# A change to a kernel

A Trainium2 kernel in raw Bass. Each change is traced through the code before it is run; then its result is given, and at the end why.

## The inputs

The reference program's inputs, by name, type and shape:

~~~text
L0_attn_a_x_in: float32 [8, 512, 128]
L0_attn_a_W_in: float32 [128, 256]
L0_attn_a_W_x: float32 [128, 160]
L0_attn_a_W_dt: float32 [128, 128]
L0_attn_a_b_dt: float32 [128]
L0_attn_a_A_log: float32 [128, 16]
L0_attn_a_D_param: float32 [128]
L0_attn_a_W_out: float32 [128, 128]
L0_attn_a_ln_g: float32 [128]
L0_attn_a_ln_b: float32 [128]
L0_attn_b_Wq: float32 [128, 128]
L0_attn_b_Wk: float32 [128, 128]
L0_attn_b_Wv: float32 [128, 128]
L0_attn_b_Wo: float32 [128, 128]
L0_attn_b_bo: float32 [128]
L0_ffn_w_gate: float32 [352, 128]
L0_ffn_w_up: float32 [352, 128]
L0_ffn_w_down: float32 [128, 352]
L1_attn_a_Wq: float32 [128, 1024]
L1_attn_a_Wk: float32 [128, 1024]
L1_attn_a_Wv: float32 [128, 1024]
L1_attn_a_Wo: float32 [1024, 128]
L1_attn_a_Wf: float32 [128, 16]
L1_attn_a_bf: float32 [16]
L1_attn_a_Wg: float32 [128, 1024]
L1_attn_a_qnw: float32 [1024]
L1_attn_a_knw: float32 [1024]
L1_attn_a_onw: float32 [64]
L1_attn_a_kconv_w: float32 [1024, 4]
L1_attn_a_vconv_w: float32 [1024, 4]
L1_attn_b_qkv_w: float32 [384, 128]
L1_attn_b_qkv_b: float32 [384]
L1_attn_b_out_w: float32 [128, 128]
L1_attn_b_out_b: float32 [128]
L1_ffn_weight: float32 [128, 128]
~~~

## The kernel

This version passes the check below. Parts that the changes do not touch are left out, as marked.

~~~python
from collections import namedtuple
from contextlib import ExitStack
import concourse.bass as bass
from concourse import mybir
F32 = mybir.dt.float32
BF16 = mybir.dt.bfloat16
I32 = mybir.dt.int32
ALU = mybir.AluOpType
ACT = mybir.ActivationFunctionType
AX_X = mybir.AxisListType.X
P = 128
D = 128
B = 8
T = 512
NT = T // P
N_STATE = 16
FF = 352
FQ = 16
FB = FF // FQ
KF = 3
HEADS_A = 16
DH_A = 64
GA = HEADS_A // 2
TAPS = 4
WIN = 2
# ... lines 26 to 28 left out
DH_B = D // HEADS_B
ROPE_ROWS = len(ROPE_ORDER) * DH_B
LATE = 2
# ... lines 32 to 38 stand in the diff
EXP_MASK = 0x7F800000
STEP = 2.0 ** 22
ROUND = 1.5 * STEP
ABOVE = 1.0 + 2.0 ** -21
# ... lines 43 to 60 left out
    def sb(self, name, shape, dt=F32):
        return self.stack.enter_context(self.nc.sbuf_tensor(f"{self.name}_{name}", shape, dt))
    def ps(self, name, shape, dt=F32):
        return self.stack.enter_context(self.nc.psum_tensor(f"{self.name}_ps_{name}", shape, dt))
    def sems(self, names):
        found = {n: self.nc.alloc_semaphore(f"{self.name}_{n}") for n in names.split()}
        self.used += found.values()
        return named(**found)
# ... lines 69 to 79 left out
def pipeline_pairs(engine, step, number=B):
# ... lines 81 to 120 left out
                def widen(k):
                    pe.wait_ge(s.fine, k + 1)
                    pe.wait_ge(s.kept, B)
                    pe.wait_ge(s.sq, B)
                    for j in range(HALF):
                        rows = slice(32 * j, 32 * j + 32)
                        pe.matmul(wide[HALF * k + j][:, :], w.rowsel[rows, :], fine[k][rows, :], start=True, stop=True).then_inc(s.wide, 1)
# ... lines 128 to 183 left out
def prepare_weights(nc, w, X):
    with Stage(nc, "prep") as st:
        nblk = (2 * KF * P + FF) // FQ
        raw = st.sb("raw", [P, nblk, FQ])
        amax = st.sb("amax", [P, nblk])
        scale = st.sb("scale", [P, nblk])
        inv = st.sb("inv", [P, nblk])
        xn = st.sb("xn", [P, nblk, FQ])
        above = st.sb("above", [P, nblk])
        mag = st.sb("mag", [P, nblk, FQ])
        q = st.sb("q", [P, nblk, FQ])
        prod = [st.ps(f"prod{k}", [P, P]) for k in range(2)]
        bias_ps = st.ps("bias", [P, 1])
        tr = [st.ps(f"tr{k}", [P, 512]) for k in range(3)]
        s = st.sems("zero load x step quant prod copied tr trc act")
        with st.block() as block:
# ... lines 200 to 214 left out
            def _(dve):
# ... lines 216 to 220 left out
                    dve.wait_ge(s.step, n)
# ... lines 222 to 228 stand in the diff
                step(dve.tensor_reduce(amax[:, :], raw[:, :, :], AX_X, ALU.max, apply_absolute_value=True))
                step(dve.tensor_scalar(scale[:, :], amax[:, :], 1.0 / 6.0, 1e-12, ALU.mult, ALU.max))
                step(dve.tensor_scalar(above[:, :], amax[:, :], ABOVE / 6.0, ABOVE * 1e-12, ALU.mult, ALU.max))
# ... lines 232 to 279 left out
def ssm_stages(nc, w, X, XN):
    with Stage(nc, "ssm") as outer:
# ... lines 282 to 402 left out
        with Stage(nc, "scan") as st:
            PAIRS = N_STATE // 2
# ... lines 405 to 508 left out
                    def gate(m):
                        pool.wait_ge(s.ysum, m + 1)
                        pool.tensor_tensor(DX[:, m, :], DX[:, m, :], SZ[:, m, :], ALU.mult).then_inc(s.gated, 1)
# ... lines 512 to 535 left out
                    def widen(k):
                        pe.wait_ge(s.fine, k + 1)
                        for j in range(HALF):
                            rows = slice(32 * j, 32 * j + 32)
                            pe.matmul(wide[HALF * k + j][:, :], w.rowgain[rows, :], fine[k][rows, :], start=True, stop=True).then_inc(s.wide, 1)
# ... lines 541 to 573 left out
def ffn0_stages(nc, w, X):
    XB = P // FQ
    PAIRS = B // 2
    def widen(t, n):
        return t.rearrange("p (n o) -> p n o", o=1).broadcast_to([P, t.shape[1], n])
    with Stage(nc, "ffn") as outer:
        XQ = outer.sb("xq", [P, B, T])
        with Stage(nc, "fx") as st:
            TOK = 2 * NT
            NB = TOK * XB
            RING = 3
# ... lines 585 to 588 left out
            amax, normed, above, inv, both = (st.sb(n, [P, PAIRS, NB]) for n in ("amax", "normed", "above", "inv", "both"))
            size, mag, tot, q, xq = ([st.sb(f"{n}{k}", [P, NB, FQ]) for k in range(2)] for n in ("size", "mag", "tot", "q", "xq"))
            s = st.sems("cent sq lnv rough var v1 v2 rstd amax normed above inv both xn size mag tot q xq back out")
            with st.block() as block:
# ... lines 593 to 628 left out
                    def sizes(k):
                        act.wait_ge(s.xn, k + 1)
                        act.wait_ge(s.mag, max(k - 1, 0))
                        act.wait_ge(s.tot, max(k - 1, 0))
                        act.activation(size[k % 2][:, :, :], cps[(PAIRS + k) % RING][:, :, :], ACT.Abs, scale=STEP).then_inc(s.size, 1)
# ... lines 634 to 652 left out
                    def maxima(k):
                        dve.wait_ge(s.sq, TOK * (k + 1))
                        dve.tensor_reduce(amax[:, k, :], cps[k % RING][:, :, :], AX_X, ALU.max, apply_absolute_value=True).then_inc(s.amax, 1)
                    def tokens(t):
                        return t[:, :, :].rearrange("p k (t a) -> p (k t) a", t=TOK)
# ... lines 658 to 678 left out
                    def scaled(k):
                        xn = cps[(PAIRS + k) % RING][:, :, :]
                        dve.wait_ge(s.both, 1)
                        dve.wait_ge(s.cent, PAIRS + k + 1)
                        dve.tensor_tensor(xn, xn, widen(both[:, k, :], FQ), ALU.mult).then_inc(s.xn, 1)
                    def total(k):
                        dve.wait_ge(s.size, k + 1)
                        dve.wait_ge(s.q, max(k - 1, 0))
                        dve.tensor_scalar(mag[k % 2][:, :, :], size[k % 2][:, :, :], ROUND, None, ALU.max).then_inc(s.mag, 1)
                        dve.wait_ge(s.mag, k + 1)
                        dve.tensor_tensor(tot[k % 2][:, :, :], mag[k % 2][:, :, :], cps[(PAIRS + k) % RING][:, :, :], ALU.add).then_inc(s.tot, 1)
# ... lines 690 to 699 left out
                def _(pool):
                    for k in range(PAIRS):
                        pool.wait_ge(s.tot, k + 1)
                        pool.wait_ge(s.xq, max(k - 1, 0))
                        pool.tensor_tensor(q[k % 2][:, :, :], tot[k % 2][:, :, :], mag[k % 2][:, :, :], ALU.subtract).then_inc(s.q, 1)
                        pool.wait_ge(s.q, k + 1)
                        pool.wait_ge(s.back, max(2 * k - 2, 0))
# ... lines 707 to 858 stand in the diff
        uT = st.sb("uT", [P, T])
        V = st.sb("v", [P, NT, P + 1])
        AT = [st.sb(f"at{k}", [P, T - k * P]) for k in range(NT)]
# ... lines 862 to 864 left out
        ups, vps = st.ps("u", [P, T]), st.ps("v", [P, NT, P])
        aps = [st.ps(f"a{k}", [P, T]) for k in range(2)]
        yps = [st.ps(f"y{k}", [P, P + 1]) for k in range(2)]
        tps = st.ps("t", [P, T])
        s = st.sems("ones xc u v uc vc a ac mask y rs ri yt t x")
        with st.block() as block:
            def turn(pe, i, t):
                pe.wait_ge(s.yt, NT * i + t + 1)
                pe.wait_ge(s.x, i)
                pe.transpose(tps[:, t * P:(t + 1) * P], YT[t % 2][:, :], w.ident[:, :]).then_inc(s.t, 1)
# ... lines 875 to 936 left out
def norm_ffn1_stage(nc, w, X, out=None):
    HALF = B // 2
    with Stage(nc, "sf") as st:
# ... lines 940 to 947 left out
        with st.block() as block:
# ... lines 949 to 959 left out
                def widen(k):
                    pe.wait_ge(s.fine, k + 1)
                    pe.wait_ge(s.scaled, HALF * k)
                    for j in range(HALF):
                        rows = slice(32 * j, 32 * j + 32)
                        m = pe.matmul(rps[j][:, :], w.rowsel[rows, :], fine[k][rows, :], start=True, stop=True)
                    m.then_inc(s.wide, 1)
# ... lines 967 to 1037 left out
            if out is not None:
                @block.sync
                def _(sp):
                    for b in range(0, B, 2):
                        sp.wait_ge(s.x, b + 2)
# ... lines 1043 to 1048 stand in the diff
        held = named(
# ... lines 1050 to 1058 stand in the diff
        NC, CR, MHL = held.nc, held.cr, held.mhl
        s = st.sems("ones zero made f ab e ln mn ng cum hi r1 mid r2 lo put")
        with st.block() as block:
            @block.sync
            def _(sp):
                sp.dma_start(held.vec[:, :, :], w.vecg_dram.rearrange("g p c -> p g c")).then_inc(held.loaded, 16)
# ... lines 1065 to 1070 stand in the diff
                sp.dma_start(ncum_rows, NC[:, :, :]).then_inc(held.stored, 16)
# ... lines 1072 to 1087 left out
            def _(dve):
# ... lines 1089 to 1107 left out
                dve.wait_ge(s.hi, 1)
                dve.tensor_tensor(r1[:, :], cum[:, :], NC[:, 0, :], ALU.subtract).then_inc(s.r1, 1)
                dve.wait_ge(s.r1, 1)
                dve.tensor_copy(NC[:, 1, :], r1[:, :]).then_inc(s.mid, 1)
                dve.wait_ge(s.mid, 1)
# ... lines 1113 to 1124 stand in the diff
    CUT = T // FOLD
    ENDING = U // WIN + 2
    rows_dram = nc.dram_tensor("rms_rows", (U // WIN + 4, 96, CUT), F32, kind="Internal").ap()
    roots_dram = rows_dram.rearrange("j (r s) c -> j r (s c)", s=FOLD)
    def real(u):
        return 0 <= u < U
    def seen(u, each=1):
        return each * min(max(u, 0), U)
# ... lines 1133 to 1139 left out
    with Stage(nc, "fu") as st:
        wp, wo, vec = held.wp, held.wo, held.vec
# ... lines 1142 to 1152 left out
        DS = st.sb("ds", [P, 2, T - P])
        RB, RO = st.sb("rb", [P, 2, T]), [st.sb(f"ro{k}", [P, T]) for k in range(2)]
        QN = [st.sb(f"qn{k}", [P, T]) for k in range(3)]
        KN = [st.sb(f"kn{k}", [P, T]) for k in range(3)]
        QM = [st.sb(f"qm{k}", [P, T], BF16) for k in range(2)]
# ... lines 1158 to 1164 stand in the diff
        VAR, ROOT, STEP1, STEP2 = (st.sb(n, [96, CUT]) for n in ("var", "root", "step1", "step2"))
        R = [st.sb(f"r{k}", [96, CUT]) for k in range(2)]
# ... lines 1167 to 1175 stand in the diff
            return 1 if a % 2 == 1 and a < AHEAD - NEAR else 0
# ... lines 1177 to 1205 left out
        with st.block() as block:
# ... lines 1207 to 1213 stand in the diff
                        n, g = divmod(u, GA)
                        sp.wait_ge(s.sc, seen(u - 2, 3))
# ... lines 1216 to 1221 stand in the diff
                        for j in range(2):
                            for h in range(2):
                                row = ROWS * j + 2 * (u % WIN) + h
                                sp.dma_start(RB[head(h), j, :], roots_dram[u // WIN, row:row + 1, :].broadcast_to([64, T])).then_inc(s.rb, 16)
# ... lines 1226 to 1248 left out
                for k in range(3):
# ... lines 1250 to 1255 stand in the diff
                def scores(b, blocks):
                    k, q, cr = KN[b % 3], QN[b % 3], CR[b % 3]
# ... lines 1258 to 1264 left out
                    for t, at in blocks:
                        for j in range(2):
                            for h in range(2):
# ... lines 1268 to 1280 stand in the diff
                                m = pe.matmul(mps[:, h, at + t * P + 64 * j:at + t * P + 64 * j + 64], w.past2[head(h), j, :], w.eye2[head(h), 0, 0:64], start=False, stop=(j == 1 and t == blocks[-1][0]))
                    m.then_inc(s.mx, 1)
# ... lines 1283 to 1295 left out
                for i in range(-AHEAD, U + OUT + 3):
# ... lines 1297 to 1307 left out
                    if real(a):
                        n, g = divmod(a, GA)
                        pe.wait_ge(s.q2, a)
                        pe.matmul(sps[:, 0, :], wp[:, g, 0, :], XN[:, n, :], start=True, stop=True).then_inc(s.qp, 1)
                    if real(b):
                        pe.wait_ge(s.ml, b + 1)
                        for t in range(NT):
                            k = pe.transpose(mps[:, 1, :].bitcast(BF16)[:, t * P:(t + 1) * P], MHL[:, t, :, :].rearrange("p h c -> p (h c)"), w.identb[:, :])
# ... lines 1316 to 1322 stand in the diff
                    if real(e):
# ... lines 1324 to 1334 left out
                    if real(b):
                        pe.wait_ge(s.qn, b + 1)
                        pe.wait_ge(s.kn, b + 1)
                        pe.wait_ge(crs[b % 3], 32 * (b // 3 + 1))
                        pe.wait_ge(s.q2, seen(a + 1))
                        pe.wait_ge(s.sg, seen(c + 1))
                        scores(b, ((0, 0),))
# ... lines 1342 to 1348 stand in the diff
                    if real(p):
                        pe.wait_ge(s.vc, seen(f + 1))
                        pe.wait_ge(s.ex, 3 * p + 3)
                        pe.wait_ge(s.nc, p)
                        values(p)
                    if real(b):
# ... lines 1355 to 1361 stand in the diff
                        pe.wait_ge(s.q2, d + 1)
# ... lines 1363 to 1374 left out
                    if real(b):
# ... lines 1376 to 1382 stand in the diff
                act.wait_ge(held.loaded, 16 * (GA + 2))
                for i in range(-AHEAD, U + OUT + 1):
# ... lines 1385 to 1393 left out
                    def sums():
# ... lines 1395 to 1462 left out
                    if real(u):
                        act.wait_ge(s.mx, seen(u - 1, 3))
                        act.wait_ge(s.qn, u + 1)
                        act.activation(QM[u % 2][:, :], QN[u % 3][:, :], ACT.Copy).then_inc(s.qm, 1)
                        act.wait_ge(s.kn, u + 1)
# ... lines 1468 to 1473 stand in the diff
                def output(o):
                    dve.wait_ge(s.gated, o + 1)
                    dve.wait_ge(ros[o % 2], 32 * (o // 2 + 1))
                    dve.wait_ge(s.wo, o // 2)
# ... lines 1478 to 1485 left out
                def begin(i):
# ... lines 1487 to 1489 left out
                    dve.tensor_scalar(ROOT[r, :].bitcast(I32), VAR[r, :].bitcast(I32), 1, 0x7fffffff, ALU.logical_shift_right, ALU.bitwise_xor).then_inc(s.bits, 1)
                    if j >= ENDING:
                        newton(dve, j, r)
                dve.wait_ge(held.loaded, 16 * (GA + 2))
                for i in range(-AHEAD, U + 1):
                    a, e, m, b, c, o, u = i + AHEAD, i + NEAR, i + 1, i, i - OUT, i - OUT - 1, i + 2
                    q, v = windows(i - 1) if i % WIN == 1 else (None, None)
                    def tap(a, j, k, at, before, done):
                        dve.wait_ge(before, a + 1)
                        w = 3 + TAPS * k + TAPS - 1 - j
                        acc = KV[:, at, j:T]
# ... lines 1501 to 1512 stand in the diff
                        tap(a, 2, 0, place(a), s.k1, s.k2)
# ... lines 1514 to 1519 left out
                    if real(e):
                        tap(e, 1, 1, 1, s.tapv, s.v1)
                        tap(e, 2, 1, 1, s.v1, s.v2)
# ... lines 1523 to 1529 stand in the diff
                        means(v)
                    if real(a):
                        dve.wait_ge(s.thk, a + 1)
                        dve.wait_ge(s.kn, seen(a - KR + 1))
# ... lines 1534 to 1536 left out
                    if real(u):
                        dve.wait_ge(s.rb, 64 * (u + 1))
                        dve.wait_ge(s.set, 4)
                        dve.wait_ge(s.sc, seen(u - 2, 3))
                        dve.wait_ge(s.qm, seen(u - 2))
                        dve.wait_ge(s.qc, u + 1)
# ... lines 1543 to 1550 stand in the diff
# ... lines 1551 to 1610 left out
        parts = [outer.sb(n, [P, 2, B, T], BF16) for n in ("hi", "mid", "lo")]
# ... lines 1612 to 1617 left out
        for j, part in ((0, qp), (1, kp)):
# ... lines 1619 to 1627 left out
        comps, sums = st.ps("b", [P, 2, T]), st.ps("s", [P, 2, T])
        rb, rot, d1 = ([st.sb(f"{n}{k}", [P, 2, T]) for k in range(2)] for n in ("rb", "rot", "d1"))
        sq, cl, ln = (st.sb(n, [P, 2, T]) for n in ("sq", "cl", "ln"))
        s = st.sems("main comp v vc ra rb rot sq ss cl ln r un hi d1 mid lo put put0")
        def real(n):
            return 0 <= n < B
# ... lines 1634 to 1732 left out
def rope_attend(nc, w, X, XN, V, parts_dram, stack, first, parts, un):
    ROWS = ROPE_ROWS
    PAIRS = HEADS_B // 2
    GROUPS = HEADS_B // 4
    STEPS = GROUPS * NT
    U = 2 * STEPS
# ... lines 1739 to 1741 left out
    with Stage(nc, "rt") as st:
# ... lines 1743 to 1750 left out
        RING = 3
# ... lines 1752 to 1754 left out
        tps = fps[:, :].rearrange("p (t a b) -> p t a b", t=NT, a=4)
# ... lines 1756 to 1845 left out
                def turn(g):
                    pe.wait_ge(s.osb, g + 1)
                    pe.wait_ge(s.ot, g)
                    if g % GROUPS == 0:
                        pe.wait_ge(s.x, g // GROUPS)
                    for t in range(NT):
                        m = pe.transpose(tps[:, t, :, :].rearrange("p a b -> p (a b)"), osb[g % 2][:, t * P:(t + 1) * P], w.ident[:, :])
                    m.then_inc(s.t, 1)
# ... lines 1854 to 1921 left out
                def turned(n):
                    dve.wait_ge(s.t2, n + 1)
                    dve.wait_ge(s.f, n)
                    dve.tensor_copy(otc[:, :], fps[:, :]).then_inc(s.otc, 1)
                def residual(n):
                    dve.wait_ge(s.f, n + 1)
                    dve.scalar_tensor_tensor(X[:, n, :], fps[:, :], w.bias1[:, 0:1], X[:, n, :], ALU.add, ALU.add).then_inc(s.x, 1)
# ... lines 1929 to 1954 left out
def hybrid_kernel(nc, d, out, stop=99):
    Stage.opened.clear()
    with Stage(nc, "w") as st:
        X = st.sb("X", [P, B, T])
        XN = st.sb("XN", [P, B, T])
        tiles = {}
        loads = []
        def tile(name, dt=F32, dram=None):
            src = d[dram or name]
            t = st.sb(name, list(src.shape), dt)
            idx = tuple(slice(None) for _ in src.shape)
# ... lines 1966 to 1980 stand in the diff
        prepare_weights(nc, w, X)
# ... lines 1982 to 1991 left out
        lo, hi = stop if isinstance(stop, tuple) else (0, stop)
# ... lines 1993 to 1996 left out
def constants():
    import numpy as np
    bf = mybir.dt.np(BF16)
    eye = np.eye(P, dtype=np.float32)
    rows = np.where(np.arange(P) % 32 == 0, 1.0, 0.0)[:, None]
    c = {"ones_mean": np.full((P, P), 1.0 / D, np.float32), "center": (eye - 1.0 / D).astype(np.float32),
         "rowsel": (rows * np.ones((1, P))).astype(np.float32), "ident": eye, "identb": eye.astype(bf), "neg": np.full((P, P), -1.0, np.float32)}
    head, low = np.arange(P) // DH_A, np.arange(P) % DH_A
    sums, outs = np.zeros((P, WIN, 32), np.float32), np.zeros((P, WIN, 32), np.float32)
    c["seld"] = np.zeros((P, 2, WIN, 32), np.float32)
    for u in range(WIN):
        for h in range(2):
            sums[head == h, u, 2 * u + h] = 1.0 / DH_A
# ... lines 2010 to 2018 stand in the diff
    future = np.where(r[None, :] > r[:, None], -1e30, 0.0).astype(np.float32)
    c["mask2"] = np.stack([future[low], future[64 + low]], axis=1).astype(bf)
# ... lines 2021 to 2028 left out
    inv = (np.float32(1.0) / np.float32(1250.0) ** (np.arange(half, dtype=np.float32) / np.float32(half))).astype(np.float32)
# ... lines 2030 to 2043 left out
    wf = np.zeros((D, 2, 32), np.float32)
    for k in range(2):
        wf[:, k, HEADS_A * k:HEADS_A * k + HEADS_A] = i["L1_attn_a_Wf"]
    bf = np.concatenate([i["L1_attn_a_bf"]] * B)
# ... lines 2048 to 2054 left out
    cols = [i["L1_attn_a_qnw"].reshape(GA, P, 1), i["L1_attn_a_knw"].reshape(GA, P, 1), np.broadcast_to(onw[None, :, None], (GA, P, 1)),
            i["L1_attn_a_kconv_w"].reshape(GA, P, TAPS), i["L1_attn_a_vconv_w"].reshape(GA, P, TAPS)]
# ... lines 2057 to 2078 left out
~~~

## The check

Each version is built for the chip and then run in the instruction-level simulator with its race detector on. The run must end, and the outputs must be finite and agree with the reference within bounds. A version can fail by a data race, a semaphore race, a deadlock, NaN or inf, wrong values, a read of memory that it has not written, or a refusal by the build. The simulator fills memory that was never written with NaN and refuses most reads of bytes that still belong to an earlier tile.

## Change 1, to the kernel above

~~~diff
--- before.py
+++ after.py
@@ -32,7 +32,7 @@
 EXP_D, EXP_A, EXP_B, EXP_G, EXP_E, EXP_C = 9.557909280388952, -16.7478739225984, 247.29594496008946, 17499.974169242923, -28150.28595142394, 4.583029329376204e-05
 LOAD_FIRST = 16 * 4 * len(ROPE_ORDER)
 EARLY = ("vecs", "wk0", "wq0", "wv0", "wo0T", "outT", "alog", "ffnT", "ident", "center", "ones_mean", "rowsel")
-LATER = ("rowgain", "win", "wx", "wbc", "wdt", "wout", "neg", "wf", "selq", "selk", "selo", "seld", "pick", "eye2", "mask2", "past2", "identb", "qk1", "v1",
+LATER = ("rowgain", "win", "wx", "wbc", "wdt", "wout", "neg", "wf", "selq", "selk", "selo", "seld", "eye2", "mask2", "past2", "identb", "qk1", "v1",
          "bqk", "cos", "sin", "ones_dh")
 LN_EPS = 1e-5
 RMS_EPS = 1e-6
@@ -222,7 +222,7 @@
                 for k in range(2):
                     pad = (k * KF + 2) * P // FQ
                     dve.memset(raw[FF - 2 * P:P, pad:pad + P // FQ, :], 0.0).then_inc(s.zero, 1)
-                for k, v in enumerate((LN_EPS, RMS_EPS, 1.0, 10.397207708399179, -ROUND, ROUND, ABOVE * 1e-12)):
+                for k, v in enumerate((LN_EPS, RMS_EPS, 1.0, 10.397207708399179)):
                     dve.memset(w.consts[:, k:k + 1], v)
                 dve.wait_ge(s.zero, 2)
                 dve.wait_ge(s.load, 16 * 5)
@@ -707,152 +707,138 @@
                         pool.tensor_tensor(xq[k % 2][:, :, :], q[k % 2][:, :, :], widen(above[:, k, :], FQ), ALU.mult).then_inc(s.xq, 1)
                     pool.wait_ge(s.xq, PAIRS)
         with Stage(nc, "fh") as st:
-            PAIRS, LAG = NT * B // 2, 2
-            gps = st.ps("g", [P, 2, T])
-            ups = st.ps("u", [P, 2, T])
-            tps = [st.ps(f"t{k}", [P, KF, P]) for k in range(2)]
-            yps = [st.ps(f"y{k}", [P, T]) for k in range(2)]
-            gt, size, mag, tot = ([st.sb(f"{n}{k}", [P, 2, FB, FQ]) for k in range(2)] for n in ("gt", "size", "mag", "tot"))
-            h = [st.sb(f"h{k}", [P, 2, FB, FQ]) for k in range(3)]
-            q, hq = ([st.sb(f"{n}{k}", [P, FB, FQ]) for k in range(NT)] for n in ("q", "hq"))
+            G = NT * B
+            LAG = 2
+            gps = [st.ps(f"g{k}", [P, FF]) for k in range(2)]
+            ups = [st.ps(f"u{k}", [P, FB, FQ]) for k in range(4)]
+            tps = st.ps("t", [P, KF, P])
+            yps = st.ps("y", [P, T])
+            gt, q, hq = ([st.sb(f"{n}{k}", [P, FB, FQ]) for k in range(NT)] for n in ("gt", "q", "hq"))
+            size, mag, tot = ([st.sb(f"{n}{k}", [P, 2, FB, FQ]) for k in range(2)] for n in ("size", "mag", "tot"))
             amax, above, inv = ([st.sb(f"{n}{k}", [P, 2, FB]) for k in range(4)] for n in ("amax", "above", "inv"))
             HT = [st.sb(f"ht{k}", [P, KF, T]) for k in range(2)]
-            s = st.sems("g u gt h amax above inv xn size over mag tot q hq t ht y x")
-            LEAST = w.least.rearrange("p (k o) -> p k o", o=1).broadcast_to([P, 2, FB])
+            s = st.sems("g u gt h amax above inv xn size mag tot q hq t ht y x")
             flat = "p a q -> p (a q)"
-            rows = "p e a q -> p e (a q)"
-            blocks = "p e a q -> p (e a) q"
-            def real(k):
-                return 0 <= k < PAIRS
+            def real(j):
+                return 0 <= j < G
             with st.block() as block:
                 @block.tensor
                 def _(pe):
                     def tokens(j):
                         return XQ[:, j // NT, j % NT * P:(j % NT + 1) * P]
-                    def gates(k):
-                        pe.wait_ge(s.gt, k)
-                        for e in range(2):
-                            i = pe.matmul(gps[:, e, 0:FF], tokens(2 * k + e), w.gate[:, :], start=True, stop=True)
-                        i.then_inc(s.g, 1)
-                    def ups_of(k):
-                        pe.wait_ge(s.h, k)
-                        for e in range(2):
-                            i = pe.matmul(ups[:, e, 0:FF], tokens(2 * k + e), w.up[:, :], start=True, stop=True)
-                        i.then_inc(s.u, 1)
+                    def gate(j):
+                        pe.wait_ge(s.gt, max(j - 1, 0))
+                        pe.matmul(gps[j % 2][:, :], tokens(j), w.gate[:, :], start=True, stop=True).then_inc(s.g, 1)
+                    def up(j):
+                        pe.wait_ge(s.tot, max(j - 3, 0))
+                        pe.matmul(ups[j % 4][:, :, :].rearrange(flat), tokens(j), w.up[:, :], start=True, stop=True).then_inc(s.u, 1)
                     def turn(j):
                         pe.wait_ge(s.hq, j + 1)
-                        pe.wait_ge(s.ht, max(2 * j - 2, 0))
+                        pe.wait_ge(s.ht, 2 * j)
                         for c in range(KF):
                             cols = min(P, FF - c * P)
-                            i = pe.transpose(tps[j % 2][0:cols, c, :], hq[j % NT][:, c * P // FQ:(c * P + cols) // FQ, :].rearrange(flat), w.ident[:, :])
+                            i = pe.transpose(tps[0:cols, c, :], hq[j % NT][:, c * P // FQ:(c * P + cols) // FQ, :].rearrange(flat), w.ident[:, :])
                         i.then_inc(s.t, 1)
                     def down(m):
                         pe.wait_ge(s.ht, 2 * NT * (m + 1))
-                        pe.wait_ge(s.x, max(m - 1, 0))
+                        pe.wait_ge(s.x, m)
                         for c in range(KF):
-                            inner = min(P, FF - c * P)
-                            i = pe.matmul(yps[m % 2][:, :], w.down[0:inner, c, :], HT[m % 2][0:inner, c, :], start=(c == 0), stop=(c == KF - 1))
+                            rows = min(P, FF - c * P)
+                            i = pe.matmul(yps[:, :], w.down[0:rows, c, :], HT[m % 2][0:rows, c, :], start=(c == 0), stop=(c == KF - 1))
                         i.then_inc(s.y, 1)
-                    gates(0)
-                    ups_of(0)
-                    gates(1)
-                    for k in range(PAIRS + LAG + 1):
-                        if real(k + 1):
-                            ups_of(k + 1)
-                        if k > LAG and (k - LAG) % 2 == 0:
-                            down((k - LAG) // 2 - 1)
-                        if real(k - LAG):
-                            turn(2 * (k - LAG))
-                        if real(k + 2):
-                            gates(k + 2)
-                        if real(k - LAG):
-                            turn(2 * (k - LAG) + 1)
+                    for j in range(2):
+                        gate(j)
+                        up(j)
+                    for k in range(-1, G // 2 + LAG):
+                        for e in range(2):
+                            if real(2 * (k - LAG) + e):
+                                turn(2 * (k - LAG) + e)
+                            if k >= 0 and real(2 * k + 2 + e):
+                                up(2 * k + 2 + e)
+                        for e in range(2):
+                            if real(2 * k + 4 + e):
+                                gate(2 * k + 4 + e)
+                        if k > LAG and (k - LAG) % 2 == 1:
+                            down((k - LAG) // 2)
                 @block.scalar
                 def _(act):
-                    def gated(k):
-                        act.wait_ge(s.g, k + 1)
-                        act.wait_ge(s.h, max(k - 1, 0))
-                        act.activation(gt[k % 2][:, :, :, :].rearrange(rows), gps[:, :, 0:FF], ACT.Silu).then_inc(s.gt, 1)
+                    def gated(j):
+                        act.wait_ge(s.g, j + 1)
+                        act.wait_ge(s.h, max(j - NT + 1, 0))
+                        act.activation(gt[j % NT][:, :, :].rearrange(flat), gps[j % 2][:, :], ACT.Silu).then_inc(s.gt, 1)
+                    def sized(j):
+                        act.wait_ge(s.xn, j + 1)
+                        act.wait_ge(s.mag, max(j // 2 - 1, 0))
+                        act.activation(size[j // 2 % 2][:, j % 2, :, :], ups[j % 4][:, :, :], ACT.Abs, scale=STEP).then_inc(s.size, 1)
                     def turned(j):
                         m, t = divmod(j, NT)
                         act.wait_ge(s.t, j + 1)
                         act.wait_ge(s.y, max(m - 1, 0))
-                        act.activation(HT[m % 2][:, 0:2, t * P:(t + 1) * P], tps[j % 2][:, 0:2, :], ACT.Copy).then_inc(s.ht, 1)
-                        act.activation(HT[m % 2][0:FF - 2 * P, 2, t * P:(t + 1) * P], tps[j % 2][0:FF - 2 * P, 2, :], ACT.Copy).then_inc(s.ht, 1)
-                    def sized(k):
-                        act.wait_ge(s.xn, k + 1)
-                        act.wait_ge(s.over, max(k - 1, 0))
-                        act.activation(size[k % 2][:, :, :, :], h[k % 3][:, :, :, :], ACT.Abs, scale=STEP).then_inc(s.size, 1)
-                    def over(k):
-                        act.wait_ge(s.size, k + 1)
-                        act.wait_ge(s.q, max(2 * k - 2, 0))
-                        act.activation(mag[k % 2][:, :, :, :], size[k % 2][:, :, :, :], ACT.Relu, bias=w.below_round).then_inc(s.over, 1)
-                    def limited(k):
-                        act.wait_ge(s.over, k + 1)
-                        act.activation(mag[k % 2][:, :, :, :], mag[k % 2][:, :, :, :], ACT.Identity, bias=w.at_round).then_inc(s.mag, 1)
-                    gated(0)
-                    for k in range(PAIRS + LAG):
-                        if real(k + 1):
-                            gated(k + 1)
-                        if real(k - LAG):
-                            turned(2 * (k - LAG))
-                        if real(k):
-                            sized(k)
-                            over(k)
-                        if real(k - LAG):
-                            turned(2 * (k - LAG) + 1)
-                        if real(k):
-                            limited(k)
+                        act.activation(HT[m % 2][:, 0:2, t * P:(t + 1) * P], tps[:, 0:2, :], ACT.Copy).then_inc(s.ht, 1)
+                        act.activation(HT[m % 2][0:FF - 2 * P, 2, t * P:(t + 1) * P], tps[0:FF - 2 * P, 2, :], ACT.Copy).then_inc(s.ht, 1)
+                    for k in range(-1, G // 2 + LAG):
+                        for part, j in ((gated, 2 * k + 2), (turned, 2 * (k - LAG)), (sized, 2 * k)):
+                            for e in range(2):
+                                if real(j + e):
+                                    part(j + e)
                 @block.vector
                 def _(dve):
-                    def product(k):
-                        dve.wait_ge(s.gt, k + 1)
-                        dve.wait_ge(s.u, k + 1)
-                        dve.wait_ge(s.tot, max(k - 2, 0))
-                        dve.tensor_tensor(h[k % 3][:, :, :, :].rearrange(rows), gt[k % 2][:, :, :, :].rearrange(rows), ups[:, :, 0:FF], ALU.mult).then_inc(s.h, 1)
-                    def maxima(k):
-                        dve.wait_ge(s.h, k + 1)
-                        dve.tensor_reduce(amax[k % 4][:, :, :].rearrange("p e a -> p (e a)"), h[k % 3][:, :, :, :].rearrange(blocks), AX_X, ALU.max, apply_absolute_value=True).then_inc(s.amax, 1)
+                    def product(j):
+                        h = ups[j % 4][:, :, :].rearrange(flat)
+                        dve.wait_ge(s.gt, j + 1)
+                        dve.wait_ge(s.u, j + 1)
+                        dve.tensor_tensor(h, gt[j % NT][:, :, :].rearrange(flat), h, ALU.mult).then_inc(s.h, 1)
+                    def maxima(j):
+                        dve.wait_ge(s.h, j + 1)
+                        dve.tensor_reduce(amax[j // 2 % 4][:, j % 2, :], ups[j % 4][:, :, :], AX_X, ALU.max, apply_absolute_value=True).then_inc(s.amax, 1)
                     def scales(k):
                         r = k % 4
-                        dve.wait_ge(s.amax, k + 1)
+                        dve.wait_ge(s.amax, 2 * k + 2)
                         dve.wait_ge(s.hq, max(2 * k - 6, 0))
-                        dve.scalar_tensor_tensor(above[r][:, :, :], amax[r][:, :, :], ABOVE / 6.0, LEAST, ALU.mult, ALU.max).then_inc(s.above, 1)
+                        dve.tensor_scalar(above[r][:, :, :], amax[r][:, :, :], ABOVE / 6.0, ABOVE * 1e-12, ALU.mult, ALU.max).then_inc(s.above, 1)
                         dve.wait_ge(s.above, k + 1)
                         dve.reciprocal(inv[r][:, :, :], above[r][:, :, :]).then_inc(s.inv, 1)
-                    def scaled(k):
-                        hk = h[k % 3][:, :, :, :].rearrange(blocks)
-                        dve.wait_ge(s.inv, k + 1)
-                        dve.tensor_tensor(hk, hk, widen(inv[k % 4][:, :, :].rearrange("p e a -> p (e a)"), FQ), ALU.mult).then_inc(s.xn, 1)
-                    def total(k):
-                        dve.wait_ge(s.mag, k + 1)
+                    def scaled(j):
+                        dve.wait_ge(s.inv, j // 2 + 1)
+                        dve.tensor_tensor(ups[j % 4][:, :, :], ups[j % 4][:, :, :], widen(inv[j // 2 % 4][:, j % 2, :], FQ), ALU.mult).then_inc(s.xn, 1)
+                    def sizes(k):
+                        dve.wait_ge(s.size, 2 * k + 2)
                         dve.wait_ge(s.q, max(2 * k - 2, 0))
-                        dve.tensor_tensor(tot[k % 2][:, :, :, :], mag[k % 2][:, :, :, :], h[k % 3][:, :, :, :], ALU.add).then_inc(s.tot, 1)
-                    def residual(m):
+                        dve.tensor_scalar(mag[k % 2][:, :, :, :], size[k % 2][:, :, :, :], ROUND, None, ALU.max).then_inc(s.mag, 1)
+                    def total(j):
+                        dve.wait_ge(s.mag, j // 2 + 1)
+                        dve.tensor_tensor(tot[j // 2 % 2][:, j % 2, :, :], mag[j // 2 % 2][:, j % 2, :, :], ups[j % 4][:, :, :], ALU.add).then_inc(s.tot, 1)
+                    for k in range(G // 2 + 1):
+                        both = (2 * k, 2 * k + 1) if k < G // 2 else ()
+                        for j in both:
+                            product(j)
+                        if k:
+                            sizes(k - 1)
+                            total(2 * k - 2)
+                            total(2 * k - 1)
+                        for j in both:
+                            maxima(j)
+                        if both:
+                            scales(k)
+                        for j in both:
+                            scaled(j)
+                        m = (k - 4) // 2
+                        if k >= 5 and k % 2 == 1:
+                            dve.wait_ge(s.y, m + 1)
+                            dve.tensor_tensor(X[:, m, :], X[:, m, :], yps[:, :], ALU.add).then_inc(s.x, 1)
+                    for m in range((G // 2 - 5) // 2 + 1, B):
                         dve.wait_ge(s.y, m + 1)
-                        dve.tensor_tensor(X[:, m, :], X[:, m, :], yps[m % 2][:, :], ALU.add).then_inc(s.x, 1)
-                    for k in range(PAIRS):
-                        product(k)
-                        maxima(k)
-                        scales(k)
-                        if k >= 5 and k % 2 == 1:
-                            residual((k - 5) // 2)
-                        scaled(k)
-                        if k:
-                            total(k - 1)
-                    total(PAIRS - 1)
-                    for m in range((PAIRS - 5) // 2 + 1, B):
-                        residual(m)
+                        dve.tensor_tensor(X[:, m, :], X[:, m, :], yps[:, :], ALU.add).then_inc(s.x, 1)
                 @block.gpsimd
                 def _(pool):
-                    for j in range(2 * PAIRS):
-                        pool.wait_ge(s.tot, j // 2 + 1)
+                    for j in range(G):
+                        pool.wait_ge(s.tot, j + 1)
                         pool.wait_ge(s.hq, max(j - NT + 1, 0))
                         pool.tensor_tensor(q[j % NT][:, :, :], tot[j // 2 % 2][:, j % 2, :, :], mag[j // 2 % 2][:, j % 2, :, :], ALU.subtract).then_inc(s.q, 1)
                         pool.wait_ge(s.q, j + 1)
                         pool.wait_ge(s.t, max(j - NT + 1, 0))
                         pool.tensor_tensor(hq[j % NT][:, :, :], q[j % NT][:, :, :], widen(above[j // 2 % 4][:, j % 2, :], FQ), ALU.mult).then_inc(s.hq, 1)
-                    pool.wait_ge(s.hq, 2 * PAIRS)
+                    pool.wait_ge(s.hq, G)
 def linear_attention_stage(nc, w, X, XN):
     with Stage(nc, "la") as st:
         xc = st.sb("xc", [P, T])
@@ -1043,6 +1029,7 @@
                         sp.dma_start(out[:, b:b + 2, :], X[:, b:b + 2, :]).then_inc(s.put, 16)
                     sp.wait_ge(s.put, 16 * B // 2)
 def forgetting_attention_stages(nc, w, X, XN):
+    ncum_dram = nc.dram_tensor("ncum", (P, T), F32, kind="Internal").ap()
     ncum_rows = nc.dram_tensor("ncum_rows", (P, KF, T), BF16, kind="Internal").ap()
     with Stage(nc, "fa") as outer:
         loaded, stored = outer.sems("loaded stored")
@@ -1050,9 +1037,9 @@
             wp=outer.sb("wp", [P, GA, 4, P]), wo=outer.sb("wo", [P, GA, P]), vec=outer.sb("vec", [P, GA, 3 + 2 * TAPS]), nc=outer.sb("nc", [P, KF, T], BF16), cr=[outer.sb(f"cr{k}", [P, T], BF16) for k in range(3)], mhl=outer.sb("mhl", [P, NT, 2, DH_A], BF16),
             loaded=loaded, stored=stored,
         )
-        forget_gates(nc, w, XN, ncum_rows, held)
-        forget_units(nc, w, X, XN, ncum_rows, held)
-def forget_gates(nc, w, XN, ncum_rows, held):
+        forget_gates(nc, w, XN, ncum_dram, ncum_rows, held)
+        forget_units(nc, w, X, XN, ncum_dram, ncum_rows, held)
+def forget_gates(nc, w, XN, ncum_dram, ncum_rows, held):
     with Stage(nc, "fg") as st:
         fps = st.ps("f", [P, T])
         ab, e, ln, mn, ng, cum, r1, r2, ones = (st.sb(n, [P, T]) for n in ("ab", "e", "ln", "mn", "ng", "cum", "r1", "r2", "ones"))
@@ -1065,6 +1052,8 @@
                 for g in range(GA):
                     sp.dma_start(held.wp[:, g, :, :], w.wp_dram[g]).then_inc(held.loaded, 16)
                 sp.dma_start(held.wo[:, :, :], w.woa_dram.rearrange("g p c -> p g c")).then_inc(held.loaded, 16)
+                sp.wait_ge(s.cum, 1)
+                sp.dma_start(ncum_dram, cum[:, :]).then_inc(held.stored, 16)
                 sp.wait_ge(s.hi, 1)
                 sp.wait_ge(s.mid, 1)
                 sp.wait_ge(s.lo, 1)
@@ -1113,12 +1102,13 @@
                 dve.tensor_tensor(r2[:, :], r1[:, :], NC[:, 1, :], ALU.subtract).then_inc(s.r2, 1)
                 dve.wait_ge(s.r2, 1)
                 dve.tensor_copy(NC[:, 2, :], r2[:, :]).then_inc(s.lo, 1)
-def forget_units(nc, w, X, XN, ncum_rows, held):
+def forget_units(nc, w, X, XN, ncum_dram, ncum_rows, held):
     U = B * GA
     AHEAD = 4 * WIN
     OUT = WIN + 2
     NEAR = 2
     KR, VR, NR = 7, 3, 6
+    LOWEST = -3.0e38
     THIRDS = ((0, slice(0, P)), (1, slice(P, 320)), (3, slice(320, T)))
     ROWS = 2 * WIN
     FOLD = 32 // ROWS
@@ -1158,7 +1148,8 @@
         KM = [st.sb(f"km{k}", [P, T], BF16) for k in range(2)]
         CR, MHL = held.cr, held.mhl
         RR = st.sb("rr", [P, T], BF16)
-        nm = st.sb("nm", [P, NT, 2])
+        top = st.sb("top", [P, NT, 2])
+        NB = [st.sb(f"nb{k}", [P, 2, T]) for k in range(2)]
         SG = st.sb("sg", [P, T])
         OG = [st.sb(f"og{k}", [P, T]) for k in range(2)]
         MS = st.sb("ms", [96, T])
@@ -1167,9 +1158,10 @@
         kvps, sps, mps = (st.ps(n, [P, 2, T]) for n in ("kv", "s", "m"))
         nps, ssps = st.ps("n", [P, T]), st.ps("ss", [P, T])
         s = st.sems("set kp vp tapk tapv k1 k2 k3 v1 v2 v3 thk thv sk sv vt vc qp qc q2 kk sa so dsq msq mso fold bits ya yb yc yd y1 ye yf yg yh yi r rb ro0 ro1 put "
-                    "cr0 cr1 cr2 qn kn qm km mx red hi ml rt rr sc ex pv d1 d2 ds n2 nc gp tg sg gated og wo x")
+                    "cr0 cr1 cr2 nb0 nb1 qn kn qm km mx red hi ml rt rr sc ex pv d1 d2 ds n2 nc gp tg sg gated og wo x")
         crs = (s.cr0, s.cr1, s.cr2)
         ros = (s.ro0, s.ro1)
+        nbs = (s.nb0, s.nb1)
         def head(h):
             return slice(64 * h, 64 * h + 64)
         def place(a):
@@ -1207,7 +1199,7 @@
             @block.sync
             def _(sp):
                 sp.wait_ge(held.loaded, 16 * (GA + 2))
-                sp.wait_ge(held.stored, 16)
+                sp.wait_ge(held.stored, 32)
                 for i in range(-AHEAD, U + OUT + 2):
                     u = i + 2
                     if real(u):
@@ -1216,6 +1208,9 @@
                         for h in range(2):
                             row = HEADS_A * n + 2 * g + h
                             sp.dma_start(CR[u % 3][64 * h:64 * h + KF, :], ncum_rows[row, :, :]).then_inc(crs[u % 3], 16)
+                        row = HEADS_A * n + 2 * g
+                        sp.wait_ge(s.red, seen(u - 1, 2 * NT))
+                        sp.dma_start(NB[u % 2][:, :, :], ncum_dram[row:row + 2, :].rearrange("(o h) t -> o h t", o=1).broadcast_to([P, 2, T])).then_inc(nbs[u % 2], 16)
                         sp.wait_ge(s.put, 16 * (u // WIN + 1))
                         sp.wait_ge(s.qn, u)
                         sp.wait_ge(s.kn, u)
@@ -1250,6 +1245,7 @@
                     sp.wait_ge(crs[k], 32 * len(range(k, U, 3)))
                 sp.wait_ge(s.rb, 64 * U)
                 for k in range(2):
+                    sp.wait_ge(nbs[k], 16 * U // 2)
                     sp.wait_ge(ros[k], 32 * len(range(k, U, 2)))
             @block.tensor
             def _(pe):
@@ -1268,13 +1264,9 @@
                                 m = pe.matmul(sps[:, h, at + 64 * j:at + 64 * j + 64], w.mask2[head(h), j, :], w.eye2[head(h), 0, 0:64], start=False, stop=(j == 1 and t == blocks[-1][0]))
                     m.then_inc(s.sc, 1)
                 def maximum(u, blocks):
-                    cr = CR[u % 3]
                     for t, at in blocks:
                         for h in range(2):
                             pe.matmul(mps[:, h, at:at + (t + 1) * P], QM[u % 2][head(h), t * P:(t + 1) * P], KM[u % 2][head(h), 0:(t + 1) * P], start=(at == 0), stop=False)
-                    for t, at in blocks:
-                        for h in range(2):
-                            pe.matmul(mps[:, h, at:at + (t + 1) * P], w.pick[head(h), :], cr[head(h), 0:(t + 1) * P], start=False, stop=False)
                     for t, at in blocks:
                         for j in range(2):
                             for h in range(2):
@@ -1316,7 +1308,7 @@
                         k.then_inc(s.rt, 1)
                     if real(o) and o % 2:
                         g = o % GA
-                        pe.wait_ge(s.red, seen(b + 1, 4))
+                        pe.wait_ge(s.red, seen(b + 1, 2 * NT))
                         pe.wait_ge(s.og, o + 1)
                         pe.matmul(mps[:, 0, :], wo[:, g - 1, :], OG[0][:, :], start=True, stop=False)
                         pe.matmul(mps[:, 0, :], wo[:, g, :], OG[1][:, :], start=False, stop=True).then_inc(s.wo, 1)
@@ -1342,7 +1334,6 @@
                     if real(m):
                         pe.wait_ge(s.qm, m + 1)
                         pe.wait_ge(s.km, m + 1)
-                        pe.wait_ge(crs[m % 3], 32 * (m // 3 + 1))
                         pe.wait_ge(s.rr, seen(b + 1))
                         pe.wait_ge(s.x, seen(o + 1) // 2)
                         maximum(m, ((3, 0),))
@@ -1355,7 +1346,7 @@
                         pe.wait_ge(s.ex, 3 * b + 1)
                         scores(b, ((1, 0), (3, 3 * P)))
                     if real(m):
-                        pe.wait_ge(s.red, 4 * m + 1)
+                        pe.wait_ge(s.red, 2 * NT * m + 2)
                         maximum(m, ((0, 0), (2, P)))
                     k = d % WIN
                     if real(d):
@@ -1376,7 +1367,7 @@
                         pe.wait_ge(s.ex, 3 * b + 2)
                         scores(b, ((2, 0),))
                     if real(m):
-                        pe.wait_ge(s.red, 4 * m + 3)
+                        pe.wait_ge(s.red, 2 * NT * m + 6)
                         maximum(m, ((1, 0),))
             @block.scalar
             def _(act):
@@ -1468,6 +1459,11 @@
                         act.activation(KM[u % 2][:, :], KN[u % 3][:, :], ACT.Copy).then_inc(s.km, 1)
             @block.vector
             def _(dve):
+                def greatest(u, t, at):
+                    cols = (t + 1) * P
+                    for h in range(2):
+                        sums = mps[:, h, at:at + cols]
+                        dve.tensor_tensor_reduce(sums, sums, NB[u % 2][:, h, 0:cols], 1.0, LOWEST, ALU.add, ALU.max, top[:, t, h:h + 1]).then_inc(s.red, 1)
                 def gate(c):
                     dve.wait_ge(s.tg, c + 1)
                     dve.scalar_tensor_tensor(SG[:, :], SG[:, :], 1.0, sps[:, 1, :], ALU.add, ALU.mult).then_inc(s.sg, 1)
@@ -1501,12 +1497,12 @@
                         dve.scalar_tensor_tensor(acc, kvps[:, at, 0:T - j], vec[:, a % GA, w:w + 1], acc, ALU.mult, ALU.add).then_inc(done, 1)
                     if real(b):
                         dve.wait_ge(s.mx, 3 * b + 3)
-                        dve.tensor_reduce(nm[:, 1, :], mps[:, :, 0:2 * P], AX_X, ALU.max, negate=True).then_inc(s.red, 1)
-                        dve.wait_ge(s.red, 4 * b + 4)
+                        greatest(b, 1, 0)
+                        dve.wait_ge(s.red, 2 * NT * (b + 1))
                         dve.wait_ge(s.rt, b)
-                        dve.tensor_copy(MHL[:, :, :, 3], nm[:, :, :]).then_inc(s.hi, 1)
+                        dve.scalar_tensor_tensor(MHL[:, :, :, 3], top[:, :, :], -2.0, top[:, :, :], ALU.mult, ALU.add).then_inc(s.hi, 1)
                         dve.wait_ge(s.hi, b + 1)
-                        dve.tensor_tensor(MHL[:, :, :, 4], nm[:, :, :], MHL[:, :, :, 3], ALU.subtract).then_inc(s.ml, 1)
+                        dve.scalar_tensor_tensor(MHL[:, :, :, 4], top[:, :, :], -1.0, MHL[:, :, :, 3], ALU.mult, ALU.subtract).then_inc(s.ml, 1)
                     if real(a):
                         tap(a, 1, 0, place(a), s.tapk, s.k1)
                     if real(a):
@@ -1523,7 +1519,8 @@
                     if real(m):
                         dve.wait_ge(s.mx, 3 * m + 1)
                         dve.wait_ge(s.ml, m)
-                        dve.tensor_reduce(nm[:, 3, :], mps[:, :, :], AX_X, ALU.max, negate=True).then_inc(s.red, 1)
+                        dve.wait_ge(nbs[m % 2], 16 * (m // 2 + 1))
+                        greatest(m, 3, 0)
                     if real(e):
                         tap(e, 3, 1, 1, s.v2, s.v3)
                     if v is not None:
@@ -1543,8 +1540,8 @@
                         dve.scalar_tensor_tensor(QN[u % 3][:, :], Q[u % KR][:, :], qw[:, u % GA:u % GA + 1], RB[:, 0, :], ALU.mult, ALU.mult).then_inc(s.qn, 1)
                     if real(m):
                         dve.wait_ge(s.mx, 3 * m + 2)
-                        dve.tensor_reduce(nm[:, 0, :], mps[:, :, 0:P], AX_X, ALU.max, negate=True).then_inc(s.red, 1)
-                        dve.tensor_reduce(nm[:, 2, :], mps[:, :, P:T], AX_X, ALU.max, negate=True).then_inc(s.red, 1)
+                        greatest(m, 0, 0)
+                        greatest(m, 2, P)
                     if real(e):
                         dve.wait_ge(s.thv, e + 1)
                         dve.wait_ge(s.vt, max(e - 1, 0))
@@ -1966,15 +1963,15 @@
             tiles[name] = t
             loads.append((src, t[idx]))
         for name in EARLY + LATER:
-            tile(name, BF16 if name in ("pick", "eye2", "mask2", "past2", "identb") else F32)
+            tile(name, BF16 if name in ("eye2", "mask2", "past2", "identb") else F32)
         for name, shape in (("u0", [P, P]), ("vo0", [P, P]), ("bias1", [P, 1]), ("gate", [P, FF]), ("up", [P, FF]), ("down", [P, KF, P]),
-                            ("decay", [P, N_STATE]), ("signT", [P, P]), ("consts", [P, 7])):
+                            ("decay", [P, N_STATE]), ("signT", [P, P]), ("consts", [P, 4])):
             tiles[name] = st.sb(name, shape)
         consts, vecs = tiles["consts"], tiles["vecs"]
-        eps_ln, eps_rms, one, half30, below_round, at_round, least = (consts[:, k:k + 1] for k in range(7))
+        eps_ln, eps_rms, one, half30 = (consts[:, k:k + 1] for k in range(4))
         sems = st.sems("early loaded passed")
         w = named(
-            **tiles, early=sems.early, loaded=sems.loaded, passed=sems.passed, early_count=len(EARLY), early_loads=loads[:len(EARLY)], loads=loads[len(EARLY):], xT_dram=d["xT"], eps_ln=eps_ln, eps_rms=eps_rms, one=one, half30=half30, below_round=below_round, at_round=at_round, least=least, ln_b=vecs[:, 8:9],
+            **tiles, early=sems.early, loaded=sems.loaded, passed=sems.passed, early_count=len(EARLY), early_loads=loads[:len(EARLY)], loads=loads[len(EARLY):], xT_dram=d["xT"], eps_ln=eps_ln, eps_rms=eps_rms, one=one, half30=half30, ln_b=vecs[:, 8:9],
             gate_dram=d["gate_w"], up_dram=d["up_w"], down_dram=d["down_w"], selbc_dram=d["selbc"], wp_dram=d["wp"], vecg_dram=d["vecg"],
             woa_dram=d["woa"],
         )
@@ -2010,9 +2007,6 @@
             outs[head == h, u, 2 * WIN * h + u] = 0.25 / DH_A
             c["seld"][:, h, u, 2 * WIN * h + u] = 1.0
     c["selq"], c["selk"], c["selo"] = sums, (0.25 * sums).astype(np.float32), outs
-    pick = np.zeros((P, P), np.float32)
-    pick[low < 3] = 1.0
-    c["pick"] = pick.astype(bf)
     hd = np.arange(P) // DH_B
     c["ones_dh"] = (hd[:, None] == hd[None, :]).astype(np.float32)
     r = np.arange(P)
~~~

### Trace

1. Inventory in diff order.
- `LATER`, `tile(...)`, `constants`: `pick` goes. `consts` shrinks from 7 to 4 columns, and `below_round`, `at_round`, `least` go.
- `fh`: 8 banks are re-split into `gps`×2, `ups`×4, `tps`, `yps`. `h` and semaphore `over` go. The product is formed in place in `ups`, and most counters run per token tile j.
- `fg`: new DRAM `ncum_dram`, filled from `cum`. `stored` now reaches 32.
- `fu`: `nm` becomes `top`, and `NB`×2 with `nb0`/`nb1` arrive. The `pick` matmuls and one `crs` wait go. `red` counts 8 per unit through `greatest`.

2. Removed names. The memset list has four values for columns 0..3. Printed users of the removed names are all in deleted lines. `LEAST` becomes the immediate `ABOVE * 1e-12`, the same number.

3. PSUM of `fh`. Tensors of 1408, 1408, 4×1408, 1536 and 2048 bytes, one per bank, make 2+4+1+1 = 8 banks. Matmul outputs are 352 or 512 columns, each within a bank. SBUF in this stage falls: `h` (8448 bytes) goes and `gt` keeps 5632 bytes.

4. Does `gate(j)` overwrite a live bank? It waits `gt >= j-1`. For j=2 that is 1, so gated(0) has read bank 0. `up(j)` waits `tot >= j-3`. For j=4 that is tot 1, and total(0) follows mag, size, xn, inv, amax and h of tile 0. Every reader of `ups[0]`, ACT included, is finished. No two engines share a bank there.

5. DVE operands. `product` takes `gt` (SBUF) and `ups` (PSUM). `scaled` and `total` also have one PSUM input. The Trainium skill's PSUM page allows one PSUM tensor input for a Vector instruction and requires 4-byte writes; both hold. Pool touches only `tot`, `mag`, `q`, `above`, `hq`, all SBUF.

6. SBUF rings in `fh`.
- `size`: slot k%2 waits `mag >= k-1`, so sizes(k-2) is done.
- `mag`/`tot`: `q >= 2k-2` covers tile 2k-3, the last of pair k-2.
- `above`: `hq >= 2k-6` covers tile 2k-7, the last of pair k-4.
- `gt`: `h >= j-3`. Pool's `q` and `hq` keep their j-4 waits.
- `HT`: `y >= m-1` covers down(m-2).
Same-engine reads after writes wait on h, amax, above, inv and mag.

7. Can `fh` stall?
- First trips: PE runs gates/ups 0,1, then gates 2,3 (gt 1,2), then ups 2,3. DVE k=0 gives xn 2, ACT k=0 sized(0,1), DVE k=1 tot 2, which frees ups 4,5.
- k=2: turn(0), up(6) with tot 3, turn(1) with ht 2. ACT reaches turned(0) after gated(6,7), whose gates were issued at PE k=1. DVE totals 2,3 need size 4 from ACT k=1.
- k=3: turns 2,3 bring ht to 8, which is down(0)'s wait.
- k=5: down(1) needs x 1. DVE k=5 does residual 0 with y 1 from PE k=3.
- Last: PE k=17 does turns 30,31 and down(7), waiting x 7. The DVE tail does m=6,7. Downs at odd k=3..17 are eight; residuals at odd k=5..15 are six plus two. No cycle.

8. `tps` is single. `turn(j)` waits `ht >= 2*j`, both copies of j-1. `yps` is single; `down(m)` waits `x >= m`. Closed.

9. `greatest` shapes. Blocks (3,0), (0,0), (2,128), (1,0) read 512, 128, 384, 256 columns, exactly what `maximum` wrote. One input is PSUM and the other SBUF `NB`; the fp32 output goes back in place. The added value is `cum`, whose three-part split was previously added through `pick`. `top*-2+top` is -top, and `-top - hi` is the remainder: the same meaning as the negated maxima.

10. `red` arithmetic for unit m: 8m+2 after block 3, 8m+6 after blocks 0 and 2, 8m+8 after block 1. PE waits `2*NT*m+2`, then `+6`; DVE waits `2*NT*(b+1)`; wo waits `seen(b+1, 8)`. All match. `greatest(m,3)` waits `ml >= m`, so `top` of unit m-1 has been consumed.

11. `NB` ring. SP before unit u waits `red >= 8(u-1)`, so unit u-2 is read. DVE waits `nbs[m%2] >= 16(m//2+1)`: unit 0 needs 16, unit 63 needs 512. The tail wait `16*U//2` is 512. One DMA per semaphore is in flight. Row `16n+2g` and the next are heads 0 and 1.

12. Does the `red` wait on SP close a cycle? At SP trip i it needs unit i reduced. DVE does that first in trip i, before waiting `rb` for u=i+2. Its `mx 3b+3` comes from PE trip i-1. CR of u was already issued. The printed waits form no cycle.

13. Removed `crs` wait. `maximum` no longer reads CR; `scores(b)` keeps `crs[b % 3]`. Closed.

14. Source of `ncum_dram`. SP waits `s.cum >= 1`, then stores `cum[:, :]`. SP in `fu` waits `stored >= 32`, both stores of 16, before any NB load, so the DRAM read is ordered.

15. Is `cum` itself safe? It belongs to `fg`, while `NC` belongs to `outer`. The printed wait for the store is only on SP in `fu`; DVE and ACT there wait on `loaded`, which does not cover it. A `fu` tensor placed over `cum` and written early would race. The stage exit, some `fg` lines and the first `fu` allocations are left out, so neither overlap nor missing order is shown. This stays the main risk.

16. Space: `NB` adds 8192 bytes per partition in `fu`, less 268 for `pick` and `consts`. The total cannot be formed.

17. Weighing. All printed counters and rings close. The riskiest new access is the DMA read of `cum` across the stage end; its DRAM result is closed by `sp.wait_ge(held.stored, 32)`, its SBUF side only by unseen stage code. If a failure comes, a data race there is likeliest. The forecast is a pass, with moderate confidence.

Verdict before the run: it passes the check (chance of passing: 62 in 100).

### Result

The version failed with a data race.

~~~text
RaceCondition: Single-core race (core 0)
WRITE(fu1_ks0) without proper synchronization with prior op READ(fg1_cum) that updates fa1_stored to 16, but this WRITE only waited on fa1_stored >= 0 since its last clear or decrement (257 increments before that are not counted). The prior op is SDMA packets on HWDGE queue of SP (qSPDynamicHW) engines 0,1,2,3,4,5,6,7,8,9,10,11,12,13,14,15 (#42 on engine 0).
Prior Instruction I-5660 :  SP DMACopy wait:S[fg1_cum]>=1 out=[dt.float32@ncum_set:[[512, 128], [1, 512]]] in=[dt.float32@fg1_cum_set:[[512, 128], [1, 512]]] queue=qSPDynamicHW mode=Copy oob_is_err=True cce_op=AluOpType.bypass single_packet=False ant_dge_precooked=True  update:S[fa1_stored]+=16
Current Instruction I-18230 : DVE TensorScalarPtr wait:S[fu1_kn]>=0 out=[dt.float32@fu1_ks0_set:[[512, 128], [1, 512]]] in=[dt.float32@fu1_ps_kv_set:[[1024, 128], [1, 512]], 1, dt.float32@fu1_kv_set:[[1024, 128], [1, 512]]] op0=AluOpType.add reverse0=False op1=AluOpType.mult reverse1=False apply_transpose=False is_tensor_scalar_addr=False is_scalar_tensor_tensor=True is_tensor_tensor_scan=False negate_second_output=False  update:S[fu1_sk]++1
~~~

## Trying a fix

Step 15 holds: the unsynchronized read is I-5660, the store of `fg1_cum` bringing `fa1_stored` to 16; the write is I-18230 into `fu1_ks0`. SP must wait for 16 inside `fg`, before its stage ends, likely ordering every engine's `fu` writes, whereas a DVE wait by itself covers only DVE.

~~~diff
--- before.py
+++ after.py
@@ -1058,4 +1058,5 @@
                 sp.wait_ge(s.mid, 1)
                 sp.wait_ge(s.lo, 1)
+                sp.wait_ge(held.stored, 16)
                 sp.dma_start(ncum_rows, NC[:, :, :]).then_inc(held.stored, 16)
             @block.tensor
~~~

Only the first store can bring `held.stored` to 16, because the second is issued after the wait, so 16 proves that `cum` has been read. The total of 32 stays. No cycle arises: the first store needs only `s.cum`. The remaining risk is that the left-out stage exit does not carry SP's wait to DVE, though tail waits in other stages suggest that it does, or that a later fault in `fu` was hidden. Chance of passing: 84 in 100.

The patched version passed the check.

The run confirms that the wait on `held.stored` inside `fg` removes the reported race, though not on a chip, where the patched version was not run. It cures the fault and gives up the overlap of the two stores. That the order reaches DVE rested on the left-out stage exit, a guess the run supports. "SP must wait" is too strong: `dve.wait_ge(held.stored, 32)` before DVE's loop would order this write too.

## Why change 1 failed

The deciding rule is the Trainium skill's DMA page: only the full completion semaphore shows that a DMA has finished. That `cum` is finished and its store issued on SP does not show that the store has read it. In the kernel before the change, the store counted on `stored` read `NC`, held in `outer`, so its source outlived `fg` and the wait could be left to SP in `forget_units`.

A chip has the same hazard: a late read would put `ks0` values into `ncum_dram`. Whether timing there lets it happen is not run.

The trace in hindsight. Step 15 found the hazard and called it the main risk, but left it open: "neither overlap nor missing order is shown". The forecast of a pass rested on an unseen stage exit that might wait for the DMA. The printed code argued otherwise: SP in `fu` waits for `stored` itself, which an exit that drained DMAs would make needless, and no printed wait on SP in `fg` is for the completion of the `cum` store. The runs fit an exit that passes on what SP has waited for, but does not itself wait for a DMA in flight.

Overlap was likely too: `fg` lists nine [P, T] tensors, while `fu` allocates many more beside the same `outer`. That `ks0` overlaps `cum` is confirmed only by the message, which gives no address.

Step 14 is correct but orders only the DRAM side. Step 17 repeated that and took the SBUF side as closed by unseen stage code; that second half was false, since nothing ordered DVE's write after the store's read. The recounts of `red`, `nbs`, downs, residuals and bytes hold.

To carry over. When a change adds a DMA that reads an inner stage's SBUF tensor and defers its completion wait to the next stage, check that each engine first writing the reused bytes is ordered after that completion. A wait on the issuing queue in the next stage protects the destination's reader there, not the source's bytes from another engine that is not ordered after that wait.
